# A change to a kernel

A Trainium2 kernel in raw Bass. Each change is traced through the code before it is run; then its result is given, and at the end why.

## The inputs

The reference program's inputs, by name, type and shape:

~~~text
L0_attn_x: float32 [8, 512, 128]
L0_attn_W_qkv: float32 [128, 384]
L0_ffn_gate_weight: float32 [32, 128]
L0_ffn_e_score_correction_bias: float32 [32]
L0_ffn_experts_gate_up: float32 [32, 128, 128]
L0_ffn_experts_down: float32 [32, 128, 64]
L0_ffn_shared_gate_w: float32 [128, 128]
L0_ffn_shared_up_w: float32 [128, 128]
L0_ffn_shared_down_w: float32 [128, 128]
L1_attn_q_w: float32 [128, 128]
L1_attn_q_b: float32 [128]
L1_attn_k_w: float32 [128, 128]
L1_attn_k_b: float32 [128]
L1_attn_v_w: float32 [128, 128]
L1_attn_v_b: float32 [128]
L1_attn_o_w: float32 [128, 128]
L1_attn_o_b: float32 [128]
L1_attn_qn_scale: float32 [128]
L1_attn_kn_scale: float32 [128]
L1_ffn_w_gate: int32 [384, 128]
L1_ffn_w_up: int32 [384, 128]
L1_ffn_w_down: int32 [128, 384]
~~~

## The kernel

This version passes the check below. Parts that the changes do not touch are left out, as marked.

~~~python
import math
from contextlib import ExitStack
import concourse.bass as bass
from concourse import mybir
F32 = mybir.dt.float32
F32R = mybir.dt.float32r
BF16 = mybir.dt.bfloat16
U32 = mybir.dt.uint32
I32 = mybir.dt.int32
ALU = mybir.AluOpType
ACT = mybir.ActivationFunctionType
AX = mybir.AxisListType
P = 128
NB = 8
T = 512
NT = T // P
H = 16
HD = P // H
HG = 4
NG = H // HG
CT = P // HG
PER_O = 2
NO = NG // PER_O
SLOT = CT // PER_O
PARTS = 3
# ... lines 26 to 28 left out
HALF = P // 2
PAIR_DIMS = HD // 2
UN = 2
NU = NG * NT * (HG // UN)
PSLOTS = 4
NE = NG * NT
E = 32
EI = 64
NPAIR = E // 2
FF = NPAIR + 1
TOPG, TOPK, NGRP = 4, 6, 8
ROUTE_SCALE = 2.5
# ... lines 41 to 45 left out
WEIGHT_SCALE = 1.0 / 127.0
S1_N = H * NT
FB = 3
LATE = 8
WARM = (5, 2, 3)
# ... lines 51 to 57 stand in the diff
LOOP_U = 11
LOOP_U1 = 14
V1_AT, RMS_AT, SCALE_AT = 10, 14, 19
FRONT_AT = (16, 21, 24, 28)
FIRST_AT, V_FIRST_AT = (2, 4, 6, 9), 13
FFN_W_AT = range(18, 30)
# ... lines 64 to 70 stand in the diff
def exists(turn, b):
    if not isinstance(b, int):
        return True
# ... lines 74 to 81 stand in the diff
def turn_before(turn, b):
    order = TURNS[:TURNS.index(turn)]
    for back in range(2):
        for t in reversed(order):
            if BANK[t] == BANK[turn] and exists(t, b - back):
                return t, back
# ... lines 88 to 94 left out
def is_first(b):
    return isinstance(b, int) and b == 0
def is_last(b):
    return isinstance(b, int) and b == NB - 1
def layernorm_buffers(ctx, nc, name):
    def sb(n, shape):
        return ctx.enter_context(nc.sbuf_tensor(f"{name}_{n}", shape, F32))
    def sem(n):
        return ctx.enter_context(nc.semaphore(f"{name}_{n}"))
# ... lines 104 to 113 left out
def layernorm_apply(nc, dve, g, ln, b, y):
    X = g["X"]
    dve.wait_ge(ln["pool"], 2 * b + 2)
    for k in range(NT):
        ins = nc.vector.tensor_scalar(X[:, b, k, :], y[:, k, :], ln["mv"][:, k, 0:1], ln["rstd"][:, k:k + 1],
                                      ALU.subtract, ALU.mult)
    ins.then_inc(ln["x_done"], 1)
def layernorm_apply_pool(nc, pool, g, ln, b, y, gate=None):
# ... lines 122 to 127 left out
        nc.gpsimd.tensor_tensor(gate[:, :], g["zero"][:, :], g["zero"][:, :], ALU.add)
    nc.gpsimd.tensor_tensor(g["X"][:, b, :, :], y[:, :, :], ln["rstd"][:, :].unsqueeze(2).broadcast_to(spread),
                            ALU.mult).then_inc(ln["x_done"], 1)
def layernorm_pool(nc, pool, g, ln, b):
    pool.wait_ge(ln["dve"], 2 * NT * (b + 1))
    nc.gpsimd.tensor_tensor(ln["ve"][:, :], ln["mv"][:, :, 1], g["eps"][:, :], ALU.add).then_inc(ln["pool"], 1)
    pool.wait_ge(ln["pool"], 2 * b + 1)
    nc.gpsimd.tensor_tensor(ln["rstd"][:, :], ln["ve"][:, :], g["neg_half"][:, :], ALU.pow).then_inc(ln["pool"], 1)
def v_tiles(flat):
    return flat[:, SLOT:].rearrange("p (k h c) -> p k h c", k=NT, h=H)
# ... lines 138 to 142 left out
def outputs_of(att, n):
    size = PER_O * HG * HD
    return att[:, :, n * size:(n + 1) * size].rearrange("p k (q j c) -> p k j q c", q=PER_O, j=HG)
def divide_outputs(nc, att, n, o, rec, done):
    to, spread = outputs_of(att, n), [P, NT, HG, HD]
    for q in range(PER_O):
        ins = nc.vector.tensor_tensor(to[:, :, :, q, :], o[:, :, :, q, 0:HD],
                                      rec[:, :, :, q].unsqueeze(3).broadcast_to(spread), ALU.mult)
    ins.then_inc(done, 1)
def scale_turned(nc, dve, turned, rec, rows, n, ready, value, rec_done, done):
    parts = turned[:, :].rearrange("p (k q c) -> p k q c", q=PER_O, c=SLOT)
    dve.wait_ge(ready, value)
    nc.vector.tensor_scalar_add(rec[:, :, :], parts[:, :, :, HD], RENORM_EPS).then_inc(rec_done, 1)
# ... lines 156 to 166 left out
def write_first_pairs(sp, scratch, parts, n, done):
    dst = scratch.rearrange("r p t -> p r t")
    for k in range(2):
        src = parts[:, n, 0:2, :] if n == 0 else parts[:, n, 1 + k:2 + k, :].broadcast_to([P, 2, T])
        sp.dma_start(dst[:, 2 * k:2 * k + 2, :], src).then_inc(done, 16)
def write_last_pairs(sp, scratch, parts, n, done):
    dst = scratch.rearrange("r p t -> p r t")
    sp.dma_start(dst[:, 4:6, :], parts[:, n, 0:3:2, :]).then_inc(done, 16)
def write_pairs(sp, scratch, parts, n, done):
    write_first_pairs(sp, scratch, parts, n, done)
    write_last_pairs(sp, scratch, parts, n, done)
def read_pairs(sp, scratch, dst, grp, done, halves=range(2)):
    for i in halves:
        src = bass.AP(tensor=scratch.tensor, offset=(i * HH + 2 * grp) * T, ap=[[H * T, QKR], [1, 2 * T]])
        sp.dma_start(dst[HALF * i:HALF * i + QKR, 2 * grp:2 * grp + 2, :], src).then_inc(done, 16)
def split_in_parts(eng, ops, src, rest, parts, k, split, parts_done, zero=None):
    first, last = (0, 2) if k % 2 == 0 else (2, 0)
    def copy(dst, a):
        if zero is None:
            return ops.tensor_copy(dst, a)
        return ops.tensor_tensor(dst, a, zero, ALU.add)
    copy(parts[:, first, :], src).then_inc(split, 1)
    eng.wait_ge(split, 3 * k + 1)
    ops.tensor_tensor(rest, src, parts[:, first, :], ALU.subtract).then_inc(split, 1)
    eng.wait_ge(split, 3 * k + 2)
    copy(parts[:, 1, :], rest).then_inc(split, 1)
    eng.wait_ge(split, 3 * k + 3)
    ops.tensor_tensor(parts[:, last, :], rest, parts[:, 1, :], ALU.subtract).then_inc(parts_done, 1)
def walk(eng, units, loop_u=LOOP_U, lead=True):
# ... lines 196 to 198 left out
    with eng.Fori(0, (NB - 2) // 2) as i:
# ... lines 200 to 205 left out
def attention0(outer, nc, g, x_t, w_qkv, select, load_more, more_in, e, m, wide):
    X, ident = g["X"], g["ident"]
    scratch = [[nc.dram_tensor(f"parts_{n}{i}", [PAIRS, P, T], BF16).ap() for i in range(2)] for n in "qk"]
    with ExitStack() as ctx:
        def sb(name, shape, dt=F32):
            return ctx.enter_context(nc.sbuf_tensor("a0_" + name, shape, dt))
        def sem(name):
            return outer.enter_context(nc.semaphore("a0_" + name))
        def at_top(name, shape, at):
            return nc.alloc_sbuf_tensor_at("a0_" + name, shape, F32 if at >= 2 * HH * T * 2 else BF16, offset=wide + at)
        w = sb("w", [P, 3, P])
        xt = [sb(f"xt{i}", [P, T]) for i in range(2)]
        size = HH * T * 2
        qs = [at_top("qs0", [P, HH, T], 0), sb("qs1", [P, HH, T], BF16)]
# ... lines 220 to 226 stand in the diff
        sel = prob[:, PSLOTS - 1, :, :].rearrange("p i t -> p (i t)").bitcast(BF16)[:, 0:2 * PARTS * PLACED * (HALF + QKR)]
        sel = sel.rearrange("p (n a j m) -> p n a j m", n=2, a=PARTS, j=PLACED)
        pool_gate = sb("pool_gate", [P, 1])
        nmax = sb("nmax", [P, 2, 2, HH * NT // 2])
        mrest = sb("mrest", [P, 2, HH * NT // 2])
        msplit = sb("msplit", [P, 2, PARTS, HH * NT // 2], BF16)
        mparts = sb("mparts", [HH * NT * PARTS, P], BF16)
        identb = sb("identb", [P, P], BF16)
        rec, att, ln = e["rec"], e["y"], e["ln0"]
# ... lines 236 to 245 stand in the diff
        first_out = [sem(f"first_out{n}") for n in "qk"]
        first_done, first_high, first_rest, first_mid, first_low = (
            sem("first_" + n) for n in ("done", "high", "rest", "mid", "low"))
        select_in, placed = sem("select_in"), [sem(f"placed{j}") for j in range(PLACED)]
        s1_done, max_done = sem("s1_done"), sem("max_done")
        mt_done, mt_chain, mt_parts, mt_copied = (sem(f"mt_{n}") for n in ("done", "chain", "parts", "copied"))
        s2_done, exp_done, pv_done = sem("s2_done"), sem("exp_done"), sem("pv_done")
        o_taken, ot_done, rec_done, att_done, sum_done = (
            sem(n) for n in ("o_taken", "ot_done", "rec_done", "att_done", "sum_done"))
        S2_C, EXP_C, PV_C, O_C, OT_C, ATT_C = NU, 2, PSLOTS // 2, 1, 2, 1
        PARTS_C, OUT_C, MAX_C, MP_C = 2, 6 * 16, 2 * 16, 2
# ... lines 257 to 262 stand in the diff
            return ps_f[0:HH * NT * PARTS, BANK[f"max{half_no}"], :].bitcast(BF16)[:, 0:P]
# ... lines 264 to 271 stand in the diff
                    write_pairs(sp, scratch[n][p], parts, n, parts_out)
            def first_stacks():
                for n in range(2):
                    sp.wait_ge(first_mid, 2 * n + 2)
                    write_first_pairs(sp, scratch[n][0], parts, n, first_out[n])
                    sp.wait_ge(first_low, 2 * n + 2)
                    write_last_pairs(sp, scratch[n][0], parts, n, first_out[n])
# ... lines 279 to 282 left out
            def ones_rows(i):
                for half in range(2):
                    src = bass.AP(tensor=g["fill"].tensor, offset=0, ap=[[0, PARTS], [1, HH * T]])
                    sp.dma_start(ks[i][HALF * half + QKR:HALF * half + MXR, :, :], src).then_inc(fill_in, 16)
# ... lines 287 to 291 left out
            def max_rows(b, p, half_no):
                sp.wait_ge(mt_copied, 2 * b + half_no + 1)
                for i in range(2):
# ... lines 295 to 303 stand in the diff
                    stack(b + 1, 1 - p, NG - 1, True)
                if qk_on:
                    parts_to_dram(b + 2, p)
                if fore:
                    max_rows(b + 1, 1 - p, 0)
                if qk_on:
# ... lines 310 to 324 stand in the diff
            sp.wait_ge(parts_out, 2 * OUT_C + OUT_C)
            for grp in range(NG - 1):
# ... lines 327 to 335 left out
        @block.scalar
        def _(act):
# ... lines 338 to 349 stand in the diff
            def take_max(b, half_no):
                k = 2 * b + half_no
                act.wait_ge(max_in, MAX_C * k + MAX_C)
                take(mparts[:, :], turned_max(half_no), mt_done, k + 1, mt_copied)
            def units(b, p, u0, u1, qk_on, fore, back, tail):
                for u in range(u0, u1):
                    if back:
                        act.wait_ge(s2_done, NU * b + u + 1 + S2_C)
                        if u % 2 == 0:
                            act.wait_ge(pv_done, NE * b + u // 2 - PSLOTS // 2 + 1 + PV_C)
                        nc.scalar.activation(prob[:, u % PSLOTS, :, :], ps_s[:, u % 2, :, :], ACT.Exp,
                                             scale=float(P) ** -0.5).then_inc(exp_done, 1)
                    for second in range(2):
# ... lines 363 to 384 stand in the diff
                    nc.scalar.activation(parts[:, n, 2 * n, in_half(i)], ps_s[:, n, i, 0:T // 2],
                                         ACT.Copy).then_inc(first_high, 1)
                for i in range(2):
                    act.wait_ge(first_rest, 2 * n + i + 1)
                    nc.scalar.activation(parts[:, n, 1, in_half(i)], rest[:, n, in_half(i)],
                                         ACT.Copy).then_inc(first_mid, 1)
            for k, (n, j) in enumerate(((0, 0), (0, 1), (1, 1))):
                act.wait_ge(first_done, 4 + (1, 3, 4)[k])
# ... lines 393 to 398 stand in the diff
        @block.tensor
        def _(pe):
            pe.sem_inc(s2_done, S2_C)
            pe.sem_inc(pv_done, PV_C)
            pe.sem_inc(ot_done, OT_C)
            def warm_up(count):
                columns = identb[:, :].unsqueeze(1).broadcast_to([P, NT, P])
# ... lines 406 to 408 left out
            warm_up(WARM[0])
            pe.wait_ge(w_in, 16)
# ... lines 411 to 426 stand in the diff
                    pe.wait_ge(placed[h // 2], 2)
                if n % (S1_N // NG) == 0:
                    pe.wait_ge(stack_in[h // HG], 64 * (b + 1))
                nc.tensor.matmul(ps_f[:, bank, :], stack_rows(qs[p], h, QKR)[:, qt * P:(qt + 1) * P],
                                 stack_rows(ks[p], h, QKR), start=True, stop=True).then_inc(s1_done, 1)
            def free_bank(b, t):
                before = turn_before(t, b)
                if before is None:
                    return
# ... lines 436 to 445 stand in the diff
                    pe.wait_ge(att_done, NO * (b - 1) + (int(t[1]) + 1) % NO + ATT_C)
            def take_turn(b, p, t, qk_on, fore, back, tail):
                if isinstance(t, int):
                    if back if t < LATE else fore:
# ... lines 450 to 463 stand in the diff
                        turn_max(b, 0)
                elif t == "max1":
                    if back:
                        free_bank(b, t)
                        turn_max(b - 1, 1)
                elif t == "o1":
                    if tail:
                        free_bank(b, t)
                        turn_o(b - 2, NO - 1)
                elif back:
# ... lines 474 to 477 left out
                    else:
                        free_bank(b, t)
                    turn_o(b - 1, int(t[1]))
            def s2(b, p, u):
# ... lines 482 to 487 stand in the diff
                for i in range(UN):
                    h = grp * HG + pair * UN + i
                    mm = nc.tensor.matmul(ps_s[:, u % 2, i, :], stack_rows(ks[p], h, MXR)[:, kt * P:(kt + 1) * P],
                                          stack_rows(qs[p], h, MXR), start=True, stop=True)
                mm.then_inc(s2_done, 1)
            def pv(b, p, e):
                grp, kt = e // NT, e % NT
                if e == 0:
                    pe.wait_ge(v_taken, b + 1)
# ... lines 497 to 510 left out
            def units(b, p, u0, u1, qk_on, fore, back, tail):
                for u in range(u0, u1):
                    if back:
                        s2(b, p, u)
                    for second in range(2):
                        if second and u % 2 and (back if u > 1 else tail):
                            if u > 1:
                                pv(b, p, u // 2 - 1)
                            else:
# ... lines 520 to 526 stand in the diff
                            pe.wait_ge(max_done, S1_N * NB)
                            pe.wait_ge(mt_copied, 2 * NB)
                            pe.wait_ge(att_done, NO * b + ATT_C)
                        if u == X_AT0[NB - 2]:
                            pe.wait_ge(ln["x_done"], NB)
                        front.tensor(pe, u)
            pe.wait_ge(xt_in[0], 16)
            for n in range(2):
# ... lines 535 to 542 stand in the diff
            pe.wait_ge(first_rest, 4)
            for j in range(PLACED):
                for n in range(2):
# ... lines 546 to 548 left out
                    for k, a in enumerate((2 * n, 1, 2 - 2 * n)):
                        mm = nc.tensor.matmul(ps_s[0:HALF + QKR, n, j, :], sel[:, n, a, j, :], parts[:, n, a, :],
# ... lines 551 to 557 left out
        def _(dve):
            dve.sem_inc(max_in, MAX_C)
            dve.sem_inc(ln["x_done"], 1)
            dve.sem_inc(att_done, ATT_C)
            dve.wait_ge(g["consts_in"], 16)
            nc.vector.tensor_copy(identb[:, :], ident[:, :]).then_inc(cleared, 1)
            for i in range(2):
                nc.vector.memset(v_tiles(va[i])[:, :, :, HD + 1:CT], 0.0)
                nc.vector.memset(va[i][:, 0:SLOT], 0.0).then_inc(cleared, 1)
                nc.vector.memset(v_tiles(va[i])[:, :, :, HD:HD + 1], 1.0).then_inc(cleared, 1)
# ... lines 568 to 575 left out
            def divide(b, n):
# ... lines 577 to 581 left out
                nc.vector.reciprocal(rec[:, :, :, :], o[:, :, :, :, HD]).then_inc(rec_done, 1)
# ... lines 583 to 587 left out
            def units(b, p, u0, u1, qk_on, fore, back, tail):
                for u in range(u0, u1):
                    for second in range(2):
                        for t in turns_of(u, second):
# ... lines 592 to 597 left out
                            if isinstance(t, int) and (back if t < LATE else fore):
                                reduce_max(*score_of(t, b), BANK[t])
                    if is_last(b):
                        front.vector(dve, u)
            for n in range(2):
                for i in range(2):
                    dve.wait_ge(first_high, 2 * n + i + 1)
                    nc.vector.tensor_tensor(rest[:, n, in_half(i)], ps_s[:, n, i, 0:T // 2],
                                            parts[:, n, 2 * n, in_half(i)], ALU.subtract).then_inc(first_rest, 1)
                for i in range(2):
# ... lines 608 to 615 stand in the diff
        @block.gpsimd
        def _(pool):
            pool.sem_inc(parts_done, 2 + PARTS_C)
            pool.sem_inc(parts_out, 2 * OUT_C)
            pool.sem_inc(split, 6)
            pool.sem_inc(mt_parts, MP_C)
            def split_max(b, half_no):
                k = 2 * b + half_no
                src = nmax[:, half_no, :, :]
                zero = g["zero"][:, :].unsqueeze(2).broadcast_to(list(mrest.shape))
                pool.wait_ge(mt_done, k)
                pool.wait_ge(max_done, S1_N * b + S1_N // 2 * (half_no + 1))
                nc.gpsimd.tensor_tensor(msplit[:, :, 0, :], src, zero, ALU.add).then_inc(mt_chain, 1)
                pool.wait_ge(mt_chain, 3 * k + 1)
                nc.gpsimd.tensor_tensor(mrest[:, :, :], src, msplit[:, :, 0, :], ALU.subtract).then_inc(mt_chain, 1)
                pool.wait_ge(mt_chain, 3 * k + 2)
                nc.gpsimd.tensor_tensor(msplit[:, :, 1, :], mrest[:, :, :], zero, ALU.add).then_inc(mt_chain, 1)
# ... lines 633 to 635 left out
            def add_x(b):
                pool.wait_ge(att_done, NO * (b + 1) + ATT_C)
                nc.gpsimd.tensor_tensor(att[:, :, :], att[:, :, :], X[:, b, :, :], ALU.add).then_inc(sum_done, 1)
            def split_qk(b, n):
                if isinstance(b, int) and b == 1:
# ... lines 641 to 648 stand in the diff
                    split_max(b, 1)
                if u0 == 0 and is_first(b):
                    front.split_weight(pool, 0)
                if u0 == 0 and tail:
                    add_x(b - 1)
                    layernorm_pool(nc, pool, g, ln, b - 1)
                    layernorm_apply_pool(nc, pool, g, ln, b - 1, att, pool_gate)
                if u1 == NU and qk_on:
                    split_qk(b + 2, 0)
                    split_qk(b + 2, 1)
# ... lines 659 to 669 stand in the diff
                        front.split_weight(pool, 5)
                if u1 == NU and is_last(b):
                    front.gpsimd(pool)
# ... lines 673 to 679 left out
class Front:
    def __init__(self, nc, g, m, ps_x, ps_l, xt):
        self.nc, self.g, self.m, self.ps_x, self.ps_l, self.xt = nc, g, m, ps_x, ps_l, xt
# ... lines 683 to 706 left out
    def scalar(self, act, u):
        if u == EXP_AT:
            act.wait_ge(self.m["l_taken"], 2)
            logits = self.g["exp_logits"][:, 0:2 * NT, :]
            self.nc.scalar.activation(logits, logits, ACT.Exp, scale=-1.0).then_inc(self.m["exp_done"], 1)
    def scalar_end(self, act):
        act.wait_ge(self.m["l_taken"], NB - 1)
        logits = self.g["exp_logits"][:, 2 * NT:(NB - 1) * NT, :]
        self.nc.scalar.activation(logits, logits, ACT.Exp, scale=-1.0).then_inc(self.m["exp_done"], 1)
# ... lines 716 to 747 left out
            nc.vector.tensor_copy(m["ct"][:, :], self.ps_x[0:E, :]).then_inc(m["ct_taken"], 1)
# ... lines 749 to 753 left out
    def gpsimd(self, pool):
        nc, m = self.nc, self.m
        for i, b in enumerate(X_POOL):
            xt = self.xt[b % 2][:, :]
# ... lines 758 to 762 left out
    def split_weight(self, pool, k):
        nc, m, n = self.nc, self.m, k // 2
        raw, hi, lo = (m[name][n][:, :, :] for name in ("raw", "hi", "lo"))
        if k % 2 == 0:
            zero = self.g["zero"][:, :].unsqueeze(2).broadcast_to([P, FF, P])
# ... lines 768 to 778 left out
class FirstOutput:
# ... lines 780 to 818 left out
    def vector(self, dve, ps, j):
        nc, e, m, rec, att = self.nc, self.e, self.m, self.rec, self.att
        last = NO * NB - 1
# ... lines 822 to 846 left out
def attention1_early(ctx, nc, first, wide):
    def sem(name):
        return ctx.enter_context(nc.semaphore("a1_" + name))
# ... lines 850 to 875 left out
PARTS_C, OUT_C, R_C, FN = 2, 6 * 16, 1, 4
# ... lines 877 to 880 left out
def rotary_product(nc, turned, ps, bias, cos, sin, third):
    if third == 0:
        return nc.vector.scalar_tensor_tensor(turned[:, 0, :], ps, bias, cos[:, :], ALU.add, ALU.mult)
    to, src = ((0, HALF), (HALF, 0))[third - 1]
    return nc.vector.scalar_tensor_tensor(turned[to:to + HALF, 1, :], ps[src:src + HALF, :], bias[src:src + HALF, :],
                                          sin[src:src + HALF, :], ALU.add, ALU.mult)
def rotary_products(nc, turned, ps, bias, cos, sin, taken):
    for third in range(3):
        ins = rotary_product(nc, turned, ps, bias, cos, sin, third)
    ins.then_inc(taken, 1)
class Head:
# ... lines 892 to 917 left out
    def scalar(self, act, k):
# ... lines 919 to 925 left out
        for n in range(2):
            hi = 2 * n
# ... lines 928 to 933 left out
    def vector_first(self, dve, k):
# ... lines 935 to 939 left out
        for n in range(2):
            hi, lo = 2 * n, 2 - 2 * n
            if k - 1 - HEAD_QK[n] in range(3):
# ... lines 943 to 946 left out
                ins = rotary_product(nc, turned, self.ps_t, c["bqk"][:, n:n + 1], c["cos"], c["sin"], third)
# ... lines 948 to 951 left out
                nc.vector.tensor_tensor(e["qk"][:, n, :], turned[:, 0, :], turned[:, 1, :],
                                        ALU.add).then_inc(e["rope_done"], 1)
# ... lines 954 to 957 left out
                nc.vector.tensor_tensor(e["rest"][:, :], e["qk"][:, n, :], e["parts"][:, n, hi, :],
                                        ALU.subtract).then_inc(e["head"][n], 1)
            if k == HEAD_PARTS[n] + 2:
                dve.wait_ge(e["head"][n], 3)
                nc.vector.tensor_tensor(e["parts"][:, n, lo, :], e["rest"][:, :], e["parts"][:, n, 1, :],
                                        ALU.subtract).then_inc(e["parts_done"], 1)
# ... lines 964 to 1019 left out
def read_weights(sp, m, row, j):
    for i in range(2):
        src = m["r"]["weights"][bass.ds(row + i, 1), :].broadcast_to([EI, T])
# ... lines 1023 to 1032 left out
def attention1(ctx, nc, g, c, e, xh, xl, ff):
    X, ident = g["X"], g["ident"]
    with ExitStack() as inner:
        def sb(name, shape, dt=F32):
            return ctx.enter_context(nc.sbuf_tensor("a1_" + name, shape, dt))
        def sem(name):
            return ctx.enter_context(nc.semaphore("a1_" + name))
        w, bqk, norm_scale, vb, ob, cos, sin = (c[n] for n in ATT1_SHAPES)
        xb, xr, ms, rr, xrh, xrl, wh, wl, turned, qk, rest, parts = (
# ... lines 1042 to 1045 left out
        xt = [e["xt0"], sb("xt1", [P, T])]
        qs = [e["qs0"], sb("qs1", [P, HH, T], BF16)]
        ks = [e["ks0"], sb("ks1", [P, HH, T], BF16)]
        va = [sb(f"va{i}", [P, SLOT + NT * H * CT]) for i in range(2)]
        prob = sb("prob", [P, PSLOTS, UN, T])
# ... lines 1051 to 1053 left out
        ps_s = inner.enter_context(nc.psum_tensor("a1_ps_s", [P, 2, UN, T], F32))
        ps_f = inner.enter_context(nc.psum_tensor("a1_ps_f", [P, 2, T], F32))
        ps_o = inner.enter_context(nc.psum_tensor("a1_ps_o", [P, T], F32))
        ps_t = inner.enter_context(nc.psum_tensor("a1_ps_t", [P, NT, P], F32))
        x_step, x_pow, xr_done, xrh_done, f_done, f_taken, rope_done, split, parts_done, parts_out, stack_in = (
            e[n] for n in ("x_step", "x_pow", "xr_done", "xrh_done", "f_done", "f_taken", "rope_done", "split",
                           "parts_done", "parts_out", "stack_in"))
        cleared, v_done, v_taken = sem("cleared"), sem("v_done"), sem("v_taken")
# ... lines 1062 to 1104 left out
            def v_product(b, p):
                pe.wait_ge(f_taken, FN * (b + 1))
                for kt in range(NT):
                    mm = nc.tensor.matmul(ps_f[:, 1, kt * P:(kt + 1) * P], xt[p][:, kt * P:(kt + 1) * P],
                                          w[:, 2, :], start=True, stop=True)
                mm.then_inc(v_done, 1)
# ... lines 1111 to 1230 left out
            def take_v(b, p):
                if not isinstance(b, int) or b >= 2:
                    dve.wait_ge(pv_done, NE * (b - 1) + PV_C)
                if isinstance(b, int) and b < 2:
                    dve.wait_ge(cleared, 2 * b + 2)
                dve.wait_ge(v_done, b + 1)
                nc.vector.tensor_tensor(v_tiles(va[p])[:, :, :, 0:HD],
                                        ps_f[:, 1, :].rearrange("p (k h d) -> p k h d", k=NT, h=H),
                                        vb[:, :].rearrange("p (h d) -> p h d", h=H).unsqueeze(1).broadcast_to(
                                            [P, NT, H, HD]), ALU.add).then_inc(v_taken, 1)
# ... lines 1241 to 1343 left out
        last = NO * NB - 1
# ... lines 1345 to 1385 left out
    def sb(name, shape):
        return ctx.enter_context(nc.sbuf_tensor("g_" + name, shape, F32))
    def sem(name):
        return ctx.enter_context(nc.semaphore(name))
    return {"X": sb("X", [P, NB, NT, P]), "ident": sb("ident", [P, P]), "eps": sb("eps", [P, NT]),
            "neg_half": sb("neg_half", [P, NT]), "zero": sb("zero", [P, 1]), "x": x, "fill": fill, "ident_in": ident_in,
            "x_in": sem("x_in"), "x_out": sem("x_out"), "consts_in": sem("consts_in"), "consts": sem("consts")}
# ... lines 1393 to 1404 left out
    def sb(name, shape, dt=F32):
        return ctx.enter_context(nc.sbuf_tensor("r_" + name, shape, dt))
# ... lines 1407 to 1435 left out
        ins = v.tensor_scalar(e1[:, :, :], g["exp_logits"][:, bass.ds(b * NT, NT), :], 1.0, None, ALU.add)
    elif k == 1:
        ins = v.reciprocal(score[:, :, :], e1[:, :, :])
    elif k == 2:
        ins = v.tensor_tensor(sfc[:, :, :], score[:, :, :], g["bias"][:, :].unsqueeze(1).broadcast_to([P, NT, E]),
                              ALU.add)
    elif k == 3:
        ins = v.tensor_reduce(r["gmax"][:, :, :], sfc[:, :, :].rearrange(groups, g=NGRP), AX.X, ALU.max)
    elif k == 4:
        ins = largest(r["gmax"])
    elif k == 5:
        ins = v.tensor_copy(r["gneed"][:, :, 0:TOPG], r["top"][:, :, 0:TOPG])
    elif k == 6:
        ins = take_out(r["gleft"], r["gneed"], r["gmax"])
    elif k == 7:
        sfc_g = sfc[:, :, :].rearrange(groups, g=NGRP)
        ins = v.scalar_tensor_tensor(sfc_g, r["gleft"][:, :, :].unsqueeze(3).broadcast_to([P, NT, NGRP, E // NGRP]),
                                     TAKEN, sfc_g, ALU.is_equal, ALU.mult)
    elif k == 8:
        ins = largest(sfc)
    elif k == 9:
        ins = v.tensor_copy(r["need"][:, :, 0:TOPK], r["top"][:, :, 0:TOPK])
    elif k == 10:
        ins = take_out(r["left"], r["need"], sfc)
    elif k == 11:
        ins = v.scalar_tensor_tensor(score[:, :, :], r["left"][:, :, :], TAKEN, score[:, :, :], ALU.is_equal, ALU.mult)
    elif k == 12:
        ins = v.tensor_reduce(den[:, :], score[:, :, :], AX.X, ALU.add)
    elif k == 13:
        ins = v.tensor_scalar_add(den[:, :], den[:, :], 1e-20)
    elif k == 14:
        ins = v.reciprocal(den[:, :], den[:, :])
    elif k == 15:
        ins = v.scalar_tensor_tensor(score[:, :, :], score[:, :, :], ROUTE_SCALE,
                                     den[:, :].unsqueeze(2).broadcast_to([P, NT, E]), ALU.mult, ALU.mult)
    ins.then_inc(vec, 1)
def feed_forward(nc, g, name, n_un, xh, xl, wg, wu, wd, m, first, after):
    with ExitStack() as ctx:
        def sb(n, shape, dt=F32):
            return ctx.enter_context(nc.sbuf_tensor(f"{name}_{n}", shape, dt))
        def sem(n):
            return ctx.enter_context(nc.semaphore(f"{name}_{n}"))
# ... lines 1478 to 1516 left out
        bank = lambda j: j % RG
# ... lines 1518 to 1579 left out
        def _(pe):
            pe.sem_inc(d_done, C)
            def product(dst, w, x_parts, j):
                hi, lo = x_parts
# ... lines 1584 to 1609 left out
            def turn(b):
# ... lines 1611 to 1779 left out
                pool.sem_inc(head.e["parts_done"], PARTS_C)
                pool.sem_inc(head.e["parts_out"], OUT_C)
                pool.sem_inc(head.e["split"], 6)
            walk(pool, step)
def last_stage(nc, g, last, prepared, xh, xl, wg, wu, wd, out):
    with ExitStack() as ctx:
        def sb(n, shape, dt=F32):
            return ctx.enter_context(nc.sbuf_tensor("ff_" + n, shape, dt))
        def sem(n):
            return ctx.enter_context(nc.semaphore("ff_" + n))
        X = g["X"]
# ... lines 1791 to 1798 left out
        ps = ctx.enter_context(nc.psum_tensor("ff_ps", [P, 8, T], F32))
# ... lines 1800 to 1821 left out
        def _(pe):
# ... lines 1823 to 1851 left out
            def turn(b):
# ... lines 1853 to 1895 left out
        def _(dve):
# ... lines 1897 to 1910 left out
            def apply_last():
                b = NB - 1
                dve.wait_ge(ln_last["pool"], 2)
                for k in range(NT):
                    ins = nc.vector.tensor_scalar(X[:, b, k, :], tiles(b)[:, k, :], ln_last["mv"][:, k, 0:1],
# ... lines 1916 to 1951 left out
def prepare_ffn_weights(nc, dve, ff, w, n):
    done = ff["done"]
    _, ints, hi, lo = ff["weights"][n // 4]
    if n:
        dve.wait_ge(done, n)
    if n % 4 == 0:
        ins = nc.vector.tensor_copy(w, ints[:, :, :])
    elif n % 4 == 1:
        ins = nc.vector.tensor_scalar(w, w, WEIGHT_SCALE, None, ALU.mult)
    elif n % 4 == 2:
        ins = nc.vector.tensor_copy(hi[:, :, :], w)
    else:
        ins = nc.vector.tensor_tensor(lo[:, :, :], w, hi[:, :, :], ALU.subtract)
    ins.then_inc(done, 1)
def program(nc, ident, fill, x, x_t, w_qkv, select, gate_t, bias, wg, wu, wd, w1, b1, v_b, o_b, qn, kn, cos, sin,
            fg, fu, fd, out):
    with ExitStack() as ctx:
        g = shared(ctx, nc, x, ident, fill)
        c1 = {n: ctx.enter_context(nc.sbuf_tensor("a1_" + n, shape, F32)) for n, shape in ATT1_SHAPES.items()}
        c1_in = ctx.enter_context(nc.semaphore("a1_in"))
        wide = nc.sbuf_usable_end // 32 * 32 - 2 * NB * T * 4 - SLOT * 4
        raw_at = nc.sbuf_base
        raw = [ctx.enter_context(nc.sbuf_tensor(f"moe_w{n}", [P, FF, P], F32)) for n in "gud"]
# ... lines 1975 to 1977 left out
        with ExitStack() as part:
            def sb(name, shape, dt=F32, ctx=part):
                return ctx.enter_context(nc.sbuf_tensor(name, shape, dt))
# ... lines 1981 to 1988 stand in the diff
                                for i, n in enumerate("hl"))
            for name in ("w_split", "x_turned", "x_copied", "x_hi", "x_free", "x_split", "l_done", "l_taken", "exp_done",
                         "ct_turned", "ct_taken", "c_out"):
                m[name] = sem(name)
            m["cw"] = nc.alloc_sbuf_tensor_at("moe_cw", [P, RC, T], F32, offset=wide - RC * T * 4)
            m["cw_in"] = [sem(f"cw_in{i}") for i in range(RC)]
            moe_in = sem("in")
            def load_moe(sp):
                for dst, src, done in zip(raw, (wg, wu, wd), m["w_in"]):
                    sp.dma_start(dst[:, :, :], src).then_inc(done, 16)
                sp.dma_start(m["gate"][:, :], gate_t).then_inc(moe_in, 16)
                sp.dma_start(g["bias"][:, :], bass.AP(tensor=bias.tensor, offset=0,
                                                      ap=[[0, P], [1, E]])).then_inc(moe_in, 16)
            def load_attention1(sp):
                for dst, src in ((c1["w"][:, :, :], w1), (c1["bqk"][:, :], b1), (c1["cos"][:, :], cos),
# ... lines 2004 to 2007 left out
                    sp.dma_start(dst, src).then_inc(c1_in, 16)
# ... lines 2009 to 2017 left out
            first = attention0(part, nc, g, x_t, w_qkv, select, load_more, all_in, early, m, wide)
            feed_forward(nc, g, "moe", FF, m["xh"], m["xl"], *zip(m["hi"], m["lo"]), m, first, (early, c1))
        with ExitStack() as part:
            def sb(name, shape, dt=F32):
                return part.enter_context(nc.sbuf_tensor(name, shape, dt))
            shape = [P, NH3, P]
            ff = {"in": part.enter_context(nc.semaphore("ff_in")), "done": part.enter_context(nc.semaphore("ff_done")),
# ... lines 2025 to 2027 left out
            last = attention1(part, nc, g, c1, early, xh, xl, ff)
# ... lines 2029 to 2094 left out
~~~

## The check

Each version is built for the chip and then run in the instruction-level simulator with its race detector on. The run must end, and the outputs must be finite and agree with the reference within bounds. A version can fail by a data race, a semaphore race, a deadlock, NaN or inf, wrong values, a read of memory that it has not written, or a refusal by the build. The simulator fills memory that was never written with NaN and refuses most reads of bytes that still belong to an earlier tile.

## Change 1, to the kernel above

~~~diff
--- before.py
+++ after.py
@@ -51,7 +51,10 @@
 PLACED = 2
 RC, CW_EARLY = 8, 3
 HH = H // 2
-V_AT, Q_AT, K_AT = 16, 25, 33
+V_AT = 16
+EARLY = [("q", 1), ("k", 1), ("v", 0), ("v", 1)] + [(name, b) for b in range(2, NB) for name in "qkv"]
+EARLY_U = 5
+EARLY_BANKS = 4
 MT_AT = (47, 11)
 OT_AT = (46, 9)
 STATS_AT = 16
@@ -64,7 +67,7 @@
 OUT_AT, SCALED_AT, PROJECT_AT, NORM1_AT, X_AT = 2, (2, 20), (2, 6), 9, 13
 ATT1_SHAPES = {"w": [P, 3 + NO, P], "bqk": [P, 2], "norm_scale": [P, 2], "vb": [P, P], "ob": [P, P], "cos": [P, T],
                "sin": [P, T]}
-GUEST_AT = {"v": V_AT, "q": Q_AT, "k": K_AT, "max0": MT_AT[0], "max1": MT_AT[1],
+GUEST_AT = {"max0": MT_AT[0], "max1": MT_AT[1],
             "o0": OT_AT[0], "o1": OT_AT[1]}
 TURNS = [t for n in range(S1_N) for t in [g for g, at in GUEST_AT.items() if at == n] + [n]]
 BANK = {t: i % FB for i, t in enumerate(TURNS)}
@@ -74,8 +77,7 @@
     if isinstance(turn, int):
         first, last = (1, NB) if turn < LATE else (0, NB - 1)
     else:
-        first, last = {"q": (0, NB - 2), "k": (0, NB - 2), "v": (0, NB - 1), "max0": (0, NB - 1),
-                       "o1": (2, NB)}.get(turn, (1, NB))
+        first, last = {"max0": (0, NB - 1), "o1": (2, NB)}.get(turn, (1, NB))
     return first <= b <= last
 def score_of(turn, b):
     return (b, turn + S1_N - LATE) if turn < LATE else (b + 1, turn - LATE)
@@ -220,7 +222,7 @@
         ks = [at_top("ks0", [P, HH, T], size), sb("ks1", [P, HH, T], BF16)]
         v_size = SLOT + NT * H * CT
         va = [at_top("va0", [P, v_size], 2 * size), sb("va1", [P, v_size])]
-        qk, rest = (at_top(name, [P, 2, T], 2 * size + v_size * 4 + i * 2 * T * 4) for i, name in enumerate(("qk", "rest")))
+        rest = at_top("rest", [P, 2, T], 2 * size + v_size * 4 + 2 * T * 4)
         parts = e["parts0"]
         prob = sb("prob", [P, PSLOTS, UN, T])
         osb = [sb("osb0", [P, T]), e["dsb"]]
@@ -236,10 +238,9 @@
         ps_s = ctx.enter_context(nc.psum_tensor("a0_ps_s", [P, 2, UN, T], F32))
         ps_f = ctx.enter_context(nc.psum_tensor("a0_ps_f", [P, FB, T], F32))
         ps_o = ctx.enter_context(nc.psum_tensor("a0_ps_o", [P, T], F32))
-        w_in, x_in, xt_in = sem("w_in"), g["x_in"], [sem(f"xt_in{i}") for i in range(2)]
+        w_in, x_in, xt_in = sem("w_in"), g["x_in"], [sem(f"xt_in{i}") for i in range(NB // 2 + 1)]
         cleared = sem("cleared")
-        q_done, k_done, v_done = sem("q_done"), sem("k_done"), sem("v_done")
-        q_taken, k_taken, v_taken = sem("q_taken"), sem("k_taken"), sem("v_taken")
+        early_done, early_taken, v_taken = sem("early_done"), sem("early_taken"), sem("v_taken")
         split, parts_done = sem("split"), sem("parts_done")
         parts_out, fill_in, max_in = sem("parts_out"), sem("fill_in"), sem("max_in")
         stack_in = [sem(f"stack_in{i}") for i in range(NG)]
@@ -257,6 +258,10 @@
         def out_bank(b, n):
             return 0 if is_last(b) else BANK[f"o{n}"]
         front = Front(nc, g, m, ps_f[:, 1, :], ps_f[:, 2, :], xt)
+        def early_x(b):
+            return xt[b][:, :] if b < 2 else prob[:, (b - 2) // UN, (b - 2) % UN, :]
+        def early_bank(j):
+            return ps_s[:, j % EARLY_BANKS // UN, j % UN, :]
         def in_half(i):
             return slice(i * T // 2, (i + 1) * T // 2)
         def turned_max(half_no):
@@ -264,8 +269,11 @@
         block = g["block"]
         @block.sync
         def _(sp):
-            def load_xt(b, p):
-                sp.dma_start(xt[p][:, :], x_t[:, bass.ds(b * T, T)]).then_inc(xt_in[p], 16)
+            def load_xt(b):
+                sp.dma_start(xt[b][:, :], x_t[:, b * T:(b + 1) * T]).then_inc(xt_in[b], 16)
+            def load_two(b):
+                sp.dma_start(prob[:, b // 2 - 1, :, :].rearrange("p i t -> p (i t)"),
+                             x_t[:, b * T:(b + 2) * T]).then_inc(xt_in[b // 2 + 1], 16)
             def parts_to_dram(b, p):
                 for n in range(2):
                     sp.wait_ge(parts_done, 2 * b + n + 1 + PARTS_C)
@@ -295,9 +303,6 @@
                     sp.dma_start(qs[p][HALF * i + QKR:HALF * i + MXR, half_no * HH // 2:(half_no + 1) * HH // 2, :],
                                  mparts[i * PARTS * HH * NT // 2:(i + 1) * PARTS * HH * NT // 2, :]).then_inc(max_in, 16)
             def step(b, p, qk_on, fore, back):
-                if qk_on:
-                    sp.wait_ge(v_done, b + 1)
-                    load_xt(b + 2, p)
                 if back:
                     max_rows(b, p, 1)
                 if fore and back:
@@ -310,15 +315,18 @@
                     sp.wait_ge(parts_out, OUT_C * (b + 3) + OUT_C)
                     for grp in range(NG - 1):
                         stack(b + 2, p, grp, True)
-            load_xt(0, 0)
+            load_xt(0)
             sp.dma_start(w[:, :, :], w_qkv.rearrange("d (a c) -> d a c", a=3)).then_inc(w_in, 16)
             sp.dma_start(sel, select.rearrange("d (n a j m) -> d n a j m", n=2, a=PARTS, j=PLACED)).then_inc(select_in, 16)
-            load_xt(1, 1)
+            load_xt(1)
             ones_rows(1)
+            load_two(2)
             first_stacks()
             for j in range(PLACED):
                 sp.wait_ge(placed[j], 2)
             ones_rows(0)
+            load_two(4)
+            load_two(6)
             sp.dma_start(X[:, :, :, :], g["x"].rearrange("b (k p) d -> p b k d", p=P)).then_inc(x_in, 16)
             parts_to_dram(1, 1)
             max_rows(0, 0, 0)
@@ -338,12 +346,21 @@
             def take(dst, src, ready, value, done):
                 act.wait_ge(ready, value)
                 nc.scalar.activation(dst, src, ACT.Copy).then_inc(done, 1)
-            def take_v(b, p):
-                take(v_tiles(va[p])[:, :, :, 0:HD],
-                     ps_f[:, BANK["v"], :].rearrange("p (k h d) -> p k h d", k=NT, h=H), v_done, b + 1, v_taken)
-            def take_qk(b, n):
-                act.wait_ge(parts_done, 2 * b + n - 1 + PARTS_C)
-                take(qk[:, n, :], ps_f[:, BANK["qk"[n]], :], (q_done, k_done)[n], b + 1, (q_taken, k_taken)[n])
+            def head_tiles(tile):
+                return tile.rearrange("p (k h d) -> p k h d", k=NT, h=H)
+            def place_v(b, p):
+                nc.scalar.activation(v_tiles(va[p])[:, :, :, 0:HD], head_tiles(m["early_v"][:, b - 2, :]),
+                                     ACT.Copy).then_inc(v_taken, 1)
+            def take_early(j):
+                name, b = EARLY[j]
+                act.wait_ge(early_done, j + 1)
+                if name == "v" and b < 2:
+                    ins = nc.scalar.activation(v_tiles(va[b])[:, :, :, 0:HD], head_tiles(early_bank(j)), ACT.Copy)
+                elif name == "v":
+                    ins = nc.scalar.activation(m["early_v"][:, b - 2, :], early_bank(j), ACT.Copy)
+                else:
+                    ins = nc.scalar.activation(m["early_qk"][:, b - 1, "qk".index(name), :], early_bank(j), ACT.Copy)
+                ins.then_inc(early_taken, 1)
             def take_o(b, n):
                 act.wait_ge(ot_done, NO * b + n - 1 + OT_C)
                 take(osb[n][:, :], ps_o[:, :], pv_done, NE * b + PER_O * NT * (n + 1) + PV_C, o_taken)
@@ -363,22 +380,20 @@
                         if second and u % 16 == 1 and (back if u > 16 else tail):
                             take_o(*((b, u // 16 - 1) if u > 16 else (b - 1, NO - 1)))
                         for t in turns_of(u, second):
-                            if fore and t == "v":
-                                take_v(b + 1, 1 - p)
-                            if qk_on and t == "q":
-                                take_qk(b + 2, 0)
-                            if qk_on and t == "k":
-                                take_qk(b + 2, 1)
+                            if fore and back and t == V_AT and not is_first(b):
+                                place_v(b + 1, 1 - p)
                             if fore and t == "max0":
                                 take_max(b + 1, 0)
                             if back and t == "max1":
                                 take_max(b, 1)
+                    if not back and u - EARLY_U in range(len(EARLY)):
+                        take_early(u - EARLY_U)
                     if is_last(b):
                         front.scalar(act, u)
             act.sem_inc(exp_done, EXP_C)
             act.sem_inc(o_taken, O_C)
             act.wait_ge(g["consts"], 3)
-            nc.scalar.activation(prob[:, 0, 0, 0:1], g["zero"][:, :], ACT.Exp)
+            nc.scalar.activation(prob[:, PSLOTS - 1, UN - 1, T - 1:T], g["zero"][:, :], ACT.Exp)
             for n in range(2):
                 for i in range(2):
                     act.wait_ge(first_done, 2 * n + i + 1)
@@ -393,6 +408,7 @@
                 nc.scalar.activation((qs, ks)[n][0][0:HALF + QKR, j, :], ps_s[0:HALF + QKR, n, j, :],
                                      ACT.Copy).then_inc(placed[j], 1)
             act.wait_ge(cleared, 5)
+            act.sem_inc(v_taken, 2)
             walk(act, units)
             front.scalar_end(act)
             take_o(NB - 1, NO - 1)
@@ -411,16 +427,19 @@
             def turn_max(b, half_no):
                 pe.wait_ge(mt_parts, 2 * b + half_no + 1 + MP_C)
                 nc.tensor.transpose(turned_max(half_no), msplit[:, :, :, :], identb[:, :]).then_inc(mt_done, 1)
-            def v_product(b, p):
-                pe.wait_ge(xt_in[p], 8 * (b - p) + 16)
-                for kt in range(NT):
-                    mm = nc.tensor.matmul(ps_f[:, BANK["v"], kt * P:(kt + 1) * P], xt[p][:, kt * P:(kt + 1) * P],
-                                          w[:, 2, :], start=True, stop=True)
-                mm.then_inc(v_done, 1)
-            def qk_product(b, p, n):
-                pe.wait_ge(xt_in[p], 8 * (b - p) + 16)
-                nc.tensor.matmul(ps_f[:, BANK["qk"[n]], :], w[:, n, :], xt[p][:, :], start=True,
-                                 stop=True).then_inc((q_done, k_done)[n], 1)
+            def early_product(j):
+                name, b = EARLY[j]
+                if b == 1 or b % 2 == 0:
+                    pe.wait_ge(xt_in[b if b < 2 else b // 2 + 1], 16)
+                if j >= EARLY_BANKS:
+                    pe.wait_ge(early_taken, j - EARLY_BANKS + 1)
+                if name == "v":
+                    for kt in range(NT):
+                        mm = nc.tensor.matmul(early_bank(j)[:, kt * P:(kt + 1) * P], early_x(b)[:, kt * P:(kt + 1) * P],
+                                              w[:, 2, :], start=True, stop=True)
+                else:
+                    mm = nc.tensor.matmul(early_bank(j), w[:, "qk".index(name), :], early_x(b), start=True, stop=True)
+                mm.then_inc(early_done, 1)
             def s1(b, p, n, bank):
                 h, qt = s1_place(n)
                 if is_first(b) and n in range(0, PLACED * 2 * NT, 2 * NT):
@@ -436,10 +455,6 @@
                 t, b = before[0], b - before[1]
                 if isinstance(t, int):
                     pe.wait_ge(max_done, S1_N * b + t - LATE + 1)
-                elif t in "qk":
-                    pe.wait_ge(q_taken if t == "q" else k_taken, b + 2)
-                elif t == "v":
-                    pe.wait_ge(v_taken, b + 1)
                 elif t in ("max0", "max1"):
                     pe.wait_ge(mt_copied, 2 * b + (t == "max0"))
                 else:
@@ -450,14 +465,6 @@
                         free_bank(b, t)
                         score_b, n = score_of(t, b - 1)
                         s1(score_b, 1 - p if t < LATE else p, n, BANK[t])
-                elif t == "v":
-                    if fore:
-                        free_bank(b, t)
-                        v_product(b, p)
-                elif t in "qk":
-                    if qk_on:
-                        free_bank(b, t)
-                        qk_product(b + 1, 1 - p, "qk".index(t))
                 elif t == "max0":
                     if fore:
                         free_bank(b, t)
@@ -482,6 +489,7 @@
                 grp, kt, pair = u // (2 * NT), u // 2 % NT, u % 2
                 if is_first(b) and u == 0:
                     pe.wait_ge(fill_in, 4 * 16)
+                    pe.wait_ge(early_taken, len(EARLY))
                 if u in (0, NU // 2):
                     pe.wait_ge(max_in, MAX_C * (2 * b + u // (NU // 2) + 1) + MAX_C)
                 pe.wait_ge(exp_done, NU * b + u - 1 + EXP_C)
@@ -520,7 +528,9 @@
                                 pv(b - 1, 1 - p, NE - 1)
                         for t in turns_of(u, second):
                             take_turn(b + 1, 1 - p, t, qk_on, fore, back, tail)
-                    if not back and 2 * u >= LATE:
+                    if not back and u - EARLY_U in range(len(EARLY)):
+                        early_product(u - EARLY_U)
+                    elif not back and 2 * u >= LATE:
                         warm_up(WARM[2])
                     if is_last(b):
                         if u == X_AT0[0]:
@@ -535,8 +545,6 @@
                 for i in range(2):
                     nc.tensor.matmul(ps_s[:, n, i, 0:T // 2], w[:, n, :], xt[0][:, in_half(i)], start=True,
                                      stop=True).then_inc(first_done, 1)
-            pe.sem_inc(q_done, 1)
-            pe.sem_inc(k_done, 1)
             pe.sem_inc(stack_in[0], 64)
             warm_up(WARM[1])
             pe.wait_ge(select_in, 16)
@@ -608,8 +616,6 @@
                     dve.wait_ge(first_mid, 2 * n + i + 1)
                     nc.vector.tensor_tensor(parts[:, n, 2 - 2 * n, in_half(i)], rest[:, n, in_half(i)],
                                             parts[:, n, 1, in_half(i)], ALU.subtract).then_inc(first_low, 1)
-            dve.sem_inc(q_taken, 1)
-            dve.sem_inc(k_taken, 1)
             dve.wait_ge(first_done, 4 + 2)
             nc.vector.tensor_copy(ks[0][0:HALF + QKR, 0, :], ps_s[0:HALF + QKR, 1, 0, :]).then_inc(placed[0], 1)
             walk(dve, units)
@@ -641,8 +647,9 @@
                     pool.wait_ge(first_out[0], OUT_C // 2)
                     pool.wait_ge(first_out[1], OUT_C // 2)
                 pool.wait_ge(parts_out, OUT_C * b + OUT_C)
-                pool.wait_ge((q_taken, k_taken)[n], b + 1)
-                split_in_parts(pool, nc.gpsimd, qk[:, n, :], rest[:, n, :], parts[:, n, :, :], 2 * b + n, split,
+                if isinstance(b, int) and b == 1:
+                    pool.wait_ge(early_taken, n + 1)
+                split_in_parts(pool, nc.gpsimd, m["early_qk"][:, b - 1, n, :], rest[:, n, :], parts[:, n, :, :], 2 * b + n, split,
                                parts_done, g["zero"][:, :].broadcast_to([P, T]))
             def units(b, p, u0, u1, qk_on, fore, back, tail):
                 if u0 == 0 and back:
@@ -659,11 +666,13 @@
                 if u1 == NU and fore:
                     if isinstance(b, int) and b == NB - 2:
                         pool.wait_ge(ln["x_done"], NB - 1)
+                        pool.wait_ge(v_taken, NB)
                         front.split_weight(pool, 1)
                         front.split_weight(pool, 2)
                     split_max(b + 1, 0)
                     if isinstance(b, int) and b < 0:
                         pool.wait_ge(x_in, 16)
+                        pool.wait_ge(early_taken, len(EARLY))
                     if isinstance(b, int) and b == NB - 2:
                         front.split_weight(pool, 3)
                         front.split_weight(pool, 4)
@@ -1981,8 +1990,13 @@
             def sem(name):
                 return part.enter_context(nc.semaphore("moe_" + name))
             g["bias"], g["exp_logits"] = sb("moe_bias", [P, E]), sb("moe_exp", [P, NB * NT, E])
-            m = {"raw": raw, "gate": sb("router_gate", [P, E]), "mark": sb("moe_mark", [P, 1]), "ct": sb("moe_ct", [E, T]),
-                 "hi": [sb(f"moe_whi{n}", [P, FF, P], F32R) for n in "gud"],
+            gate, mark, ct = sb("router_gate", [P, E]), sb("moe_mark", [P, 1]), sb("moe_ct", [E, T])
+            first_hi = sb("moe_whig", [P, FF, P], F32R)
+            early_at = nc.sbuf_base
+            m = {"raw": raw, "gate": gate, "mark": mark, "ct": ct,
+                 "early_qk": nc.alloc_sbuf_tensor_at("a0_early_qk", [P, NB - 1, 2, T], F32, offset=early_at),
+                 "early_v": nc.alloc_sbuf_tensor_at("a0_early_v", [P, NB - 2, T], F32, offset=early_at + (NB - 1) * 2 * T * 4),
+                 "hi": [first_hi] + [sb(f"moe_whi{n}", [P, FF, P], F32R) for n in "ud"],
                  "lo": [sb(f"moe_wlo{n}", [P, FF, P], F32R) for n in "gud"],
                  "r": router_buffers(part, nc, g), "w_in": [sem(f"w_in{n}") for n in "gud"]}
             m["xh"], m["xl"] = (nc.alloc_sbuf_tensor_at(f"moe_x{n}", [P, NB, T], F32R, offset=wide + i * NB * T * 4)
~~~

### Trace

1. Hunks in order.
 - Constants: `V_AT = 16`; `EARLY` (4 + 18 = 22 products), `EARLY_U = 5`, `EARLY_BANKS = 4`.
 - `GUEST_AT` and `exists` lose v, q, k, so `TURNS` has 68 entries and `BANK` shifts.
 - `qk` is dropped; `rest` keeps its offset.
 - `xt_in` becomes 5 semaphores; `early_done`, `early_taken` replace six.
 - `early_x` and `early_bank` use `prob` slots 0 to 2 and the four banks of `ps_s`.
 - Sync: `load_two` fills `prob`; the per-step reload of `xt` goes.
 - ScalarE: `place_v`, `take_early`, a moved dummy Exp, `sem_inc(v_taken, 2)`.
 - TensorE: `early_product`, `free_bank` branches removed, an `early_taken` wait in `s2`.
 - VectorE: two initial increments removed.
 - GpSimd: `split_qk` reads `early_qk`; waits on `early_taken` and `v_taken`.
 - Program: `early_qk` and `early_v` placed over later weight buffers.

2. Space and aliasing. `early_qk` is 7·2·512·4 = 28672 bytes per partition, `early_v` 6·512·4 = 12288, total 40960. After `first_hi` come two `whi` and three `wlo` of 17·128·4 = 8704, or 43520 if packed, so the router buffers lie beyond. `split_weight(pool, 0)` writes `first_hi`, outside. Splits 1 to 5 come after `pool.wait_ge(v_taken, NB)`; `v_taken` is 2 plus places for batches 2 to 7, which is 8 = NB. GpSimd's own reads of `early_qk` were waited for through `split`. This closes.

3. `prob` as input storage. `load_two(2)`, `(4)`, `(6)` write slots 0, 1, 2, and `early_x(7)` reads slot 2, half 1. `sel` is in slot 3. The dummy Exp moves to the last float of slot 3, bf16 elements 2046 and 2047. `sel` has 12·(64 + QKR) elements; QKR rows and more fit a half of 64, so it ends by 1536. Waits are `xt_in[2..4]` at 16 for b = 2, 4, 6; b = 3, 5, 7 follow on the same queue. The first Exp into `prob` follows `s2`, which waits `early_taken` 22. This closes.

4. Could `place_v` overwrite `va` under `pv`? For b = 1 it places batch 2 into `va[0]`, read by `pv(0, ...)`. Turn 16 is unit 8. ScalarE at u = 8 first waits `pv_done` at NE·b + 4 - 2 + 1 + 2 = NE·b + 5, three products into batch b, so batch b-1 is finished. The reader of batch 2 waits `v_taken` 3, met by that placement. Batch 0 reads after the 22-count wait. It closes.

5. GpSimd. `split_qk(1, 0)` waits `early_taken` 1 and `split_qk(1, 1)` waits 2; EARLY 0 and 1 are q1 and k1. Before later batches GpSimd waits for 22. In the lead pass `split_max` precedes that wait, so TensorE's max0 at turn 47 (u = 23) does not depend on products 18 to 21. No cycle follows.

6. Lead pass of TensorE. Product j runs at u = 5 + j, u = 5 to 26 of 32. From j = 4 it waits `early_taken` at j - 3, which guards reuse of banks among early products. j = 0 to 3 have no such wait; what guards their banks against the placement phase? The readers of that phase are `ps_s[0:HALF + QKR, n, j, :]`: ScalarE reads (0,0), (0,1), (1,1) and VectorE (1,0). `placed[0]` reaches 2 after (0,0) and (1,0); `placed[1]` after (0,1) and (1,1).

7. Banks of the first four: `early_bank(0)` is (0,0) at u = 5, `early_bank(1)` is (0,1) at u = 6, `early_bank(2)` is (1,0) at u = 7, `early_bank(3)` is (1,1) at u = 8. In `s1`, `n in range(0, PLACED * 2 * NT, 2 * NT)` is n = 0 and 8, with `pe.wait_ge(placed[h // 2], 2)`. By `score_of`, n = turn - 8. With two turns a unit (64 scores over 32 units), n = 0 is turn 8 at u = 4 and n = 8 is turn 16 at u = 8. Thus j = 0 and j = 2 follow `placed[0]`, and j = 3 follows `placed[1]`, since turns precede `early_product` in a unit. j = 1 at u = 6 follows only `placed[0]`.

8. Is there another path from ScalarE's read of (0,1) to the k1 product at u = 6? `xt_in[1]` is raised by a load issued before `first_stacks` and carries no ScalarE order. The `free_bank` waits at turns 11 to 13 are on `max_done`, raised by VectorE, whose printed pre-walk waits end with `first_mid` and `first_done`, both earlier than that read. `stack_in[0]` for batch 0 was raised by TensorE itself. `early_taken` would carry the order, but is first waited at j = 4. The wait for `placed[0]` shows only that ScalarE finished (0,0); its next instruction, for (0,1), may still wait or run. The max body and lines 592 to 597 are left out, and no printed line gives them a ScalarE wait.

9. Consequence. A TensorE write of bank (0,1), all partitions, and a ScalarE read of partitions 0 up to HALF + QKR of that bank are unordered. The Trainium skill (PSUM page) says engines are independent at a bank and quadrant, and that such an overlap raises a collision instead of being arbitrated. In time the read probably ends first, since n = 3 to 5 wait for three VectorE reductions; that is a schedule and not an order.

10. Remaining places. `xt` is rewritten by the front only in the last batch, after GpSimd's 22-count wait. `cleared` 5 precedes the writes of v0 and v1 into `va`. The shifted banks stay guarded because `turn_before` recomputes them; lines 88 to 94 are left out. New operands are legal: ScalarE reads PSUM and writes SBUF, GpSimd reads SBUF only, and each product stays within one bank.

11. Weighing. Memory, counts and deadlock close. One gap stands: the k1 product into `ps_s[:, 0, 1, :]` has no wait for `placed[1]`, which comes two units later. A detector that follows semaphore order should report it; only an unseen wait, or a detector that judges by actual times, would let the version through. The forecast is a data race on PSUM.

Verdict before the run: it fails with a data race (chance of passing: 32 in 100).

### Result

The version failed with a data race.

~~~text
PsumBankConflict: PSUM bank conflict (core 0): PE WRITE(a0_ps_s) and the earlier Activation READ(a0_ps_s) both use PSUM bank 1, partitions 0-31, and nothing orders them: the earlier instruction is Activation instruction #11 and engine PE is only synchronized with Activation instructions through #10.
Prior Instruction I-357 : ACT Activation wait:S[a0_first_done]>=7 out=[dt.bfloat16@a0_qs0_76_set+512:[[4096, 112], [1, 512]]] in=[dt.float32@a0_ps_s_set+512:[[2048, 112], [1, 512]], 0, 1, 0] func=ActivationFunctionType.Copy  update:S[a0_placed1]++1
Current Instruction I-1104 :  PE Matmult wait:S[a0_xt_in1]>=16 out=[dt.float32@a0_ps_s_set+512:[[2048, 128], [1, 512]]] in=[dt.float32@a0_xt1_set:[[512, 128], [1, 512]], dt.float32@a0_w_set+128:[[384, 128], [1, 128]]] start_tensor_calc=True stop_tensor_calc=True tile_size=(128, 128) tile_position=(0, 0)  update:S[a0_early_done]++1
~~~

## Trying a fix

Steps 7 to 9 found this fault: I-357 is the placement read of bank (0,1) that raises `a0_placed1`, and I-1104 is `early_product(1)`, waiting only for `a0_xt_in1`. PE knows Activation through #10, while the read is #11. The first four products need their bank's `placed` count.

~~~diff
--- before.py
+++ after.py
@@ -432,5 +432,7 @@
                 if b == 1 or b % 2 == 0:
                     pe.wait_ge(xt_in[b if b < 2 else b // 2 + 1], 16)
-                if j >= EARLY_BANKS:
+                if j < EARLY_BANKS:
+                    pe.wait_ge(placed[j % UN], 2)
+                else:
                     pe.wait_ge(early_taken, j - EARLY_BANKS + 1)
                 if name == "v":
~~~

`early_bank(j)` has second index `j % UN`, the index of the placement that `placed` counts, so each first use now follows both reads of that index. Both counts end at 2, and their matmuls are issued before the walk, so no cycle or count error arises. Later uses keep `early_taken`. The remaining risk is a second fault that the early stop hid, in the aliased buffers, the loop or left-out lines. Chance of passing: 80 in 100.

The patched version passed the check.

The patched version passed, so the check accepts the new waits and shows no second fault; it was not run on a chip. The patch cures the fault. Products 0, 2 and 3 already followed their `placed` waits through `s1`. Product 1 now also waits for the (1,1) read, since `placed[1]` must reach 2, which gives up a possible overlap of the two. All of the change is kept.

## Why change 1 failed

The deciding rule is that two engines' accesses to one PSUM bank and quadrant need an order between them. The Trainium skill's PSUM page says that the hardware does not arbitrate such an overlap and that colliding reads mostly return wrong data.

Before the change the next writer of that bank in the printed lines was `s2` of batch 0, which stands after score 8's wait for `placed[1]` in TensorE's queue. The bank that `warm_up` writes is left out.

The three score-and-reduction waits in between make an actual overlap on a chip unlikely but not excluded.

The trace in hindsight. Steps 6 to 8 decided the case, and the result confirms the pair, the bank and the missing ScalarE order.

Step 9 has one misattribution: it names the PSUM page for engines being independent. The architecture page says that; the PSUM page supplies the collision rule.

Step 1 says that `early_done` and `early_taken` replace six semaphores; `v_taken` is kept, so they replace five. Steps 8 and 9 place the `free_bank` waits one score late. By `TURNS` and `BANK`, turns 8, 10 and 12 use bank 2 and turns 9 and 11 use bank 1, so in the lead pass turns 10 to 12 (n = 2 to 4) wait for reductions, while turn 13 uses bank 0, which has no earlier user then. The count of three waits before product 1 still holds.

Step 7's units rest on `turns_of` and `s1_place`, both left out; the "#10" in the message is consistent with them. The result settles step 8's doubt about unseen waits. Step 10 leans on left-out `Front` and `turn_before` lines; the pass of the patched version is consistent with both.

To carry over. When new work is moved into PSUM banks that an earlier phase still reads, check that the first use of every bank is ordered after the other engines' accesses to that bank in that phase, by its own wait or by one earlier in the same queue, since a reuse wait that starts only at the second round leaves the first round unguarded.
